# Moving the layer-0 bias addition into x from the Vector engine to accumulating DMAs on the GpSimd queue

A Trainium2 kernel in raw Bass, reviewed for correctness before it was run.

## The reference

~~~python
import numpy as np
import jax
import jax.numpy as jnp
def _softmax(x, axis=-1):
    return jax.nn.softmax(x, axis=axis)
def _gelu(x):
    return jax.nn.gelu(x, approximate=True)
def _silu(x):
    return jax.nn.silu(x)
def _sigmoid(x):
    return jax.nn.sigmoid(x)
def _layernorm(x, axis=-1, eps=1e-5):
    m = jnp.mean(x, axis=axis, keepdims=True)
    v = jnp.var(x, axis=axis, keepdims=True)
    return (x - m) / jnp.sqrt(v + eps)
def _scatter_add(tgt, idx, src, axis=0):
    return tgt.at[idx].add(src)
def _segment_sum(src, seg, n):
    return jax.ops.segment_sum(src, seg, n)
kernel_name = 'mk_adj_preln_d2_adj_128_8f1b4a'
def setup_inputs(seed: int = 0):
    np.random.seed(seed)
    _w = jnp.asarray
    def _rec_inputs():
        import jax
        import jax.numpy as jnp
        _gk = jax.random.key(seed)
        x = 7.22e-05 + 1 * jax.random.normal(jax.random.fold_in(_gk, 1), (16, 1024, 128), jnp.float32)
        _a = jax.random.bernoulli(jax.random.fold_in(_gk, 2), 0.015625, (1024, 1024))
        _a = jnp.logical_or(_a, jnp.eye(1024, dtype=bool))
        _af = _a.astype(jnp.float32)
        _af = _af * jax.random.uniform(jax.random.fold_in(_gk, 3), (1024, 1024), jnp.float32, 0.05, 1)
        adj = _af
        return x, adj
    x, adj = _rec_inputs()
    def _L0_gnn_setup():
        import jax, jax.numpy as jnp
        import numpy as np
        B, N, C_IN, C_OUT = (8, 8192, 128, 128)
        key = jax.random.key(seed)
        k1, k2, k3, k4 = jax.random.split(key, 4)
        stdv = 1.0 / np.sqrt(C_OUT)
        X = jax.random.normal(k1, (B, N, C_IN), dtype=jnp.float32)
        adj = jax.random.uniform(k2, (N, N), dtype=jnp.float32)
        weight = jax.random.uniform(k3, (C_IN, C_OUT), minval=-stdv, maxval=stdv, dtype=jnp.float32)
        bias = jax.random.uniform(k4, (C_OUT,), minval=-stdv, maxval=stdv, dtype=jnp.float32)
        return {'X': X, 'adj': adj, 'weight': weight, 'bias': bias}
    _L0_gnn_all = _L0_gnn_setup()
    _L0_gnn_in = {k: v for k, v in _L0_gnn_all.items() if k in ('weight', 'bias', )}
    del _L0_gnn_all
    def _L1_gnn_setup():
        import jax, jax.numpy as jnp
        import numpy as np
        B, N, D = (32, 1024, 128)
        TIME_STEP = 5
        key = jax.random.key(seed)
        ks = jax.random.split(key, 12)
        s2 = 1.0 / np.sqrt(2 * D)
        s1 = 1.0 / np.sqrt(D)
        return {'input': jax.random.normal(ks[0], (B, N, D), jnp.float32), 'in_matrix': jax.random.uniform(ks[1], (N, N), jnp.float32), 'out_matrix': jax.random.uniform(ks[2], (N, N), jnp.float32), 'w3_w': jax.random.normal(ks[3], (D, 2 * D), jnp.float32) * s2, 'w3_b': jnp.zeros((D,), jnp.float32), 'u3_w': jax.random.normal(ks[4], (D, D), jnp.float32) * s1, 'u3_b': jnp.zeros((D,), jnp.float32), 'w4_w': jax.random.normal(ks[5], (D, 2 * D), jnp.float32) * s2, 'w4_b': jnp.zeros((D,), jnp.float32), 'w5_w': jax.random.normal(ks[6], (D, 2 * D), jnp.float32) * s2, 'w5_b': jnp.zeros((D,), jnp.float32), 'u5_w': jax.random.normal(ks[7], (D, D), jnp.float32) * s1, 'u5_b': jnp.zeros((D,), jnp.float32), 'time_step': TIME_STEP}
    _L1_gnn_all = _L1_gnn_setup()
    _L1_gnn_in = {k: v for k, v in _L1_gnn_all.items() if k in ('w3_w', 'w3_b', 'u3_w', 'u3_b', 'w4_w', 'w4_b', 'w5_w', 'w5_b', 'u5_w', 'u5_b', )}
    del _L1_gnn_all
    return {
        "x": x,
        "adj": adj,
        "L0_gnn_weight": _L0_gnn_in["weight"],
        "L0_gnn_bias": _L0_gnn_in["bias"],
        "L1_gnn_w3_w": _L1_gnn_in["w3_w"],
        "L1_gnn_w3_b": _L1_gnn_in["w3_b"],
        "L1_gnn_u3_w": _L1_gnn_in["u3_w"],
        "L1_gnn_u3_b": _L1_gnn_in["u3_b"],
        "L1_gnn_w4_w": _L1_gnn_in["w4_w"],
        "L1_gnn_w4_b": _L1_gnn_in["w4_b"],
        "L1_gnn_w5_w": _L1_gnn_in["w5_w"],
        "L1_gnn_w5_b": _L1_gnn_in["w5_b"],
        "L1_gnn_u5_w": _L1_gnn_in["u5_w"],
        "L1_gnn_u5_b": _L1_gnn_in["u5_b"],
    }
def reference(x, adj, L0_gnn_weight, L0_gnn_bias, L1_gnn_w3_w, L1_gnn_w3_b, L1_gnn_u3_w, L1_gnn_u3_b, L1_gnn_w4_w, L1_gnn_w4_b, L1_gnn_w5_w, L1_gnn_w5_b, L1_gnn_u5_w, L1_gnn_u5_b):
    import jax
    import jax.numpy as jnp
    def _L0_gnn_ref(X, adj, weight, bias):
        import jax, jax.numpy as jnp
        import numpy as np
        B, N, C_IN, C_OUT = (8, 8192, 128, 128)
        support = jnp.einsum('bnc,co->bno', X, weight)
        out = jnp.einsum('nm,bmo->bno', adj, support)
        return out + bias
    def _L1_gnn_ref(input, in_matrix, out_matrix, w3_w, w3_b, u3_w, u3_b, w4_w, w4_b, w5_w, w5_b, u5_w, u5_b, time_step):
        import jax, jax.numpy as jnp
        import numpy as np
        B, N, D = (32, 1024, 128)
        TIME_STEP = 5
        def step(h, _):
            m_in = jnp.einsum('nm,bmd->bnd', in_matrix, h)
            m_out = jnp.einsum('nm,bmd->bnd', out_matrix, h)
            av = jnp.concatenate([m_in, m_out], axis=-1)
            u3 = h @ u3_w.T + u3_b
            z = jax.nn.sigmoid(av @ w3_w.T + w3_b + u3)
            r = jax.nn.sigmoid(av @ w4_w.T + w4_b + u3)
            hv = jnp.tanh(av @ w5_w.T + w5_b + (r * h @ u5_w.T + u5_b))
            h = (1.0 - z) * h + z * hv
            return (h, None)
        h, _ = jax.lax.scan(step, input, None, length=time_step)
        return h
    h = jnp.maximum(_layernorm(x, axis=-1), 0.0)
    x = x + _L0_gnn_ref(h, adj, L0_gnn_weight, L0_gnn_bias)
    h = jnp.maximum(_layernorm(x, axis=-1), 0.0)
    x = x + _L1_gnn_ref(h, adj, adj, L1_gnn_w3_w, L1_gnn_w3_b, L1_gnn_u3_w, L1_gnn_u3_b, L1_gnn_w4_w, L1_gnn_w4_b, L1_gnn_w5_w, L1_gnn_w5_b, L1_gnn_u5_w, L1_gnn_u5_b, 5)
    return x
_drawn_inputs = setup_inputs
def setup_inputs(seed=0):
    import zlib
    import numpy as np
    out = dict(_drawn_inputs(seed))
    spreads = {'L1_gnn_w3_b': (0.0, 0.1),
     'L1_gnn_u3_b': (0.0, 0.1),
     'L1_gnn_w4_b': (0.0, 0.8),
     'L1_gnn_w5_b': (0.0, 0.1),
     'L1_gnn_u5_b': (0.0, 0.1)}
    factors = {}
    for name, (base, spread) in spreads.items():
        noise = np.random.default_rng([zlib.crc32(name.encode()), seed]).standard_normal(out[name].shape)
        drawn = base * np.exp(spread * noise) if base else spread * noise
        out[name] = jnp.asarray(drawn.astype(out[name].dtype))
    for name, factor in factors.items():
        out[name] = (out[name] * factor).astype(out[name].dtype)
    return out
~~~

## The kernel before

This version passed the check below.

Parts that the change does not touch are left out, as marked.

~~~python
import concourse.bass as bass
from concourse import mybir
from contextlib import ExitStack
def gnn_kernel(nc, x, adj, w0, b0, w3, b3, u3, c3, w4, b4, w5, b5, u5, c5, out):
    F32 = mybir.dt.float32
    F16 = mybir.dt.float16
    I32 = mybir.dt.int32
    ACT = mybir.ActivationFunctionType
    ALU = mybir.AluOpType
    BATCHES, NODES, D = x.shape
    P = 128
    BLOCKS = NODES // P
    HALF = NODES // 2
    HB = BLOCKS // 2
    GROUPS = BATCHES // 4
    STEPS = 5
    END = STEPS - 1
    ROUNDS = 2 + 2 * STEPS
    EPS = 1e-5
    K_A0, K_S1, K_S2, K_A1, K_S3, K_B1, K_S4 = range(7)
    KS = 7
    STEP_ORDER = (K_A0, K_S1, K_S2, K_A1, K_S3, K_B1, K_S4)
    LAYER_ORDER = (K_A0, K_S1, K_S2, K_S3, K_A1, K_B1, K_S4)
    START_ORDER = (K_A0, K_A1, K_S1, K_S2, K_S3, K_B1, K_S4)
    PLACE = {K_A0: 0, K_A1: 1, K_B1: 3, K_S2: 4, K_S4: 5, K_S3: 6, K_S1: 7}
    QUARTERS = (0, 3, 2, 1)
    POS = {0: 0, 3: 1, 2: 2, 1: 3}
    SIDES = (slice(0, 4, 3), slice(1, 3))
    SCALE16 = 1024.0
    TOP_EXP = 12
    M_SCALE = 2.0 ** -21
    M_EXP = 10 - 21
    EXP_UNIT = float(1 << 23)
    LEAST_EXP = 37.0
    NEWTON_STEPS = 3
    MOMENT_OPS = 6 + 4 * NEWTON_STEPS
    RSQRT_GUESS = float(0x5F3759DF)
    x_dram = x.rearrange("n (p b) d -> p n (b d)", b=BLOCKS)
    out_dram = out.rearrange("n (p b) d -> p n (b d)", b=BLOCKS)
    adj_dram = adj.rearrange("(p b) m -> b p m", b=BLOCKS)
    ctx = ExitStack()
    with ctx:
        def sb(name, shape, dt=F32):
            return ctx.enter_context(nc.sbuf_tensor(name, shape, dt))
        def two(name, shape, dt=F32):
            return [sb(f"{name}_{s}", shape, dt) for s in range(2)]
        def bank(name):
            return ctx.enter_context(nc.psum_tensor(name, [P, HALF], F32))
        def sem(name):
            return ctx.enter_context(nc.semaphore(name))
        t_hi = sb("t_hi", [P, KS, HB, HALF], F16)
        t_lo = sb("t_lo", [P, KS, HB, HALF], F16)
        area = sb("area", [P, 4, 4, HALF])
        adj_in = area[:, :, :, :].rearrange("p a q n -> p (a q n)").rearrange("p (b m) -> p b m", b=BLOCKS)
        h = [area[:, 0, :, :], area[:, 1, :, :]]
        z = area[:, 2, :, :]
        state_sum = z
        ident = sb("ident", [P, P])
        ones = sb("ones", [P, P])
        block_max = sb("block_max", [P, BLOCKS])
        tops = sb("tops", [P, 2])
        top_diag = sb("top_diag", [P, 2, P])
# ... lines 63 to 69 left out
        GATES, CAND = range(2)
# ... lines 71 to 76 left out
        BZ, BR, BV = range(3)
        bias_in = sb("bias_in", [P, 5])
        bias = sb("bias", [P, 3])
        b0_rows = sb("b0_rows", [P, D])
        h16_hi = two("h16_hi", [P, 4, HALF], F16)
        h16_lo = two("h16_lo", [P, 4, HALF], F16)
# ... lines 83 to 94 left out
        w_in = w_room[:, 6 * D:12 * D].rearrange("p (k d) -> p k d", d=D)
        xr = [sb(f"xr{k}", [P, 2 * BLOCKS, D])[:, :, :] for k in range(3)]
        xr.append(area[:, 3, :, :].rearrange("p q n -> p (q n)").rearrange("p (b d) -> p b d", d=D))
        ysc = sb("ysc", [P, 2 * BLOCKS, D])
        m_hi = sb("m_hi", [P, 4, HALF], F16)
        m_lo = sb("m_lo", [P, 4, HALF], F16)
# ... lines 101 to 104 left out
        rh_lo = sb("rh_lo", [P, 4, HALF], F16)
        stats = two("stats", [P, 2 * BLOCKS, 6])
        mean = two("mean", [P, 2 * BLOCKS])
        gap = two("gap", [P, 2 * BLOCKS])
        rstd = two("rstd", [P, 2 * BLOCKS])
        var_eps = two("var_eps", [P, 2 * BLOCKS])
        newton = two("newton", [P, 2 * BLOCKS])
        shift = two("shift", [P, 2 * BLOCKS])
        ps_a, ps_b, ps_c = bank("ps_a"), bank("ps_b"), bank("ps_c")
        ps_u = [bank(f"ps_u{k}") for k in range(3)]
        ps_v = [bank(f"ps_v{k}") for k in range(2)]
        U_BANK = {0: ps_u[0], 3: ps_u[1], 2: ps_u[2], 1: ps_u[0]}
        V_BANK = {0: ps_v[0], 3: ps_v[1], 2: ps_v[0], 1: ps_v[1]}
        L_BANK = {0: ps_v[0], 3: ps_v[1], 2: ps_u[0], 1: ps_u[1]}
        END_BANK = {0: ps_u[0], 3: ps_u[1], 2: ps_u[2], 1: ps_a}
        ps_adj = ps_u + ps_v
        P_BANK = {K_A0: ps_a, K_S1: ps_c, K_S2: ps_a, K_A1: ps_b, K_S3: ps_a, K_B1: ps_a, K_S4: ps_c}
        OPENS = (K_A0, K_S1, K_A1)
        w0_in = sem("w0_in")
        weights_in = sem("weights_in")
        biases_in = sem("biases_in")
        b0_in = sem("b0_in")
        adj_in_done = [sem(f"adj_in_done{k}") for k in range(BLOCKS)]
        ident_done = sem("ident_done")
        top_op = sem("top_op")
# ... lines 130 to 164 left out
        cand_ready = sem("cand_ready")
        y_ready = [sem(f"y_ready{layer}") for layer in range(2)]
        n_hi_done = [sem(f"n_hi_done{layer}") for layer in range(2)]
        c_done = sem("c_done")
# ... lines 169 to 183 left out
        h_first_done = sem("h_first_done")
        x_biased = sem("x_biased")
        moment_asked = sem("moment_asked")
        moment_op = [sem(f"moment_op{layer}") for layer in range(2)]
# ... lines 188 to 191 left out
        def rows(t, b0_, k0):
            return t[:, b0_:b0_ + HB, :].rearrange("p b (q k) -> p b q k", k=BLOCKS)[:, :, :, k0:k0 + HB]
        A11, A12 = rows(adj_in, 0, 0), rows(adj_in, 0, HB)
        A21, A22 = rows(adj_in, HB, 0), rows(adj_in, HB, HB)
        T_ROWS = {K_A0: A11, K_A1: A12, K_S4: A22, K_S1: A11, K_S2: t2_rows, K_S3: A21, K_B1: A12}
        T_ORDER = (K_A0, K_A1, K_S4, K_S1, K_S2, K_S3, K_B1)
        T_RANK = {k: n for n, k in enumerate(T_ORDER)}
        T_SUMMED = {K_S1: 1, K_S2: 2, K_S3: 3, K_B1: 4}
# ... lines 200 to 222 left out
        def n_sum(p, t, slot):
            return 2 * END * p + 2 * t + slot
        def n_layer(p, slot):
            return 2 * p + slot
        def g_step(p, t, slot):
# ... lines 228 to 238 left out
        def steps_ahead(p, t, slot, dt, to_slot):
            return t == dt and slot == to_slot and not final(p)
        def moments(e, p, layer, slot):
            n, op = n_layer(p, slot), moment_op[layer]
            c = MOMENT_OPS * n
            st, v, t, r, g = stats[slot], var_eps[slot], newton[slot], rstd[slot], gap[slot]
# ... lines 245 to 247 left out
            e.wait_ge(stats_done[layer], n + 1)
            e.tensor_tensor(mean[slot][:, :], st[:, :, 1], st[:, :, 4], op=ALU.add)
            e.tensor_tensor(g[:, :], st[:, :, 1], st[:, :, 4], op=ALU.subtract)
            e.tensor_tensor(v[:, :], st[:, :, 2], st[:, :, 5], op=ALU.add).then_inc(op, 1)
            e.wait_ge(op, c + 1)
            e.tensor_tensor(g[:, :], g[:, :], g[:, :], op=ALU.mult)
            e.tensor_scalar(mean[slot][:, :], mean[slot][:, :], -0.5, None, ALU.mult)
            e.tensor_scalar(v[:, :], v[:, :], 1.0 / D, EPS, ALU.mult, ALU.add).then_inc(op, 1)
            wait_apart(2)
            e.tensor_scalar(g[:, :], g[:, :], 0.25, None, ALU.mult).then_inc(op, 1)
            e.wait_ge(op, c + 3)
            e.tensor_tensor(v[:, :], v[:, :], g[:, :], op=ALU.add).then_inc(op, 1)
            wait_apart(4)
            e.tensor_scalar(r[:, :].bitcast(I32), v[:, :].bitcast(I32), -0.5, RSQRT_GUESS, ALU.mult, ALU.add)
            e.tensor_scalar(g[:, :], v[:, :], 0.5, None, ALU.mult).then_inc(op, 1)
            for k in range(NEWTON_STEPS):
# ... lines 264 to 268 left out
                wait_apart(4 * k + 7)
                e.tensor_scalar(t[:, :], t[:, :], -last_by, 1.5 * last_by, ALU.mult, ALU.add).then_inc(op, 1)
                e.wait_ge(op, c + 4 * k + 8)
                e.tensor_tensor(r[:, :], r[:, :], t[:, :], op=ALU.mult).then_inc(op, 1)
# ... lines 273 to 295 left out
        def _(sp):
            def batches(p, slot):
                return slice(4 * p + 2 * slot, 4 * p + 2 * slot + 2)
            def load_x(p, slot):
                n = n_layer(p, slot)
                if n == 3:
                    sp.wait_ge(t_lo_done, KS * HB)
                if n >= 4:
                    sp.wait_ge(stored[n % 4], 16 * (n // 4))
                sp.dma_start(xr[n % 4].rearrange("p (n b) d -> p n (b d)", n=2),
                             x_dram[:, batches(p, slot), :]).then_inc(x_loaded[n % 4], 16)
            def store(p, slot):
                n = n_layer(p, slot)
                sp.wait_ge(out_ready, 2 * n + 2)
                sp.dma_start(out_dram[:, batches(p, slot), :],
                             xr[n % 4].rearrange("p (n b) d -> p n (b d)", n=2)
                             ).then_inc(stored[n % 4], 16)
            def turn(p, t, slot, g):
# ... lines 314 to 349 left out
            def turn_first(p, slot):
                n = n_layer(p, slot)
                if p > 0:
                    for k in range(2):
# ... lines 354 to 361 left out
            load_x(0, 0)
            for b in range(BLOCKS):
                sp.dma_start(adj_in[:, b, :], adj_dram[b, :, :]).then_inc(adj_in_done[b], 16)
            load_x(0, 1)
# ... lines 366 to 394 left out
            store(GROUPS - 1, 0)
            n = n_layer(GROUPS - 1, 1)
            for q in QUARTERS:
                sp.wait_ge(out_ready, 2 * n + 1 + POS[q])
                sp.dma_start(out_dram[:, BATCHES - 2 + q // 2, (q % 2) * HB * D:(q % 2 + 1) * HB * D],
                             flat(quarter(xr[n % 4], q))).then_inc(stored[n % 4], 16)
            for k in range(4):
                sp.wait_ge(stored[k], 16 * (GROUPS // 2 + (3 if n % 4 == k else 0)))
        @block.gpsimd
        def _(pool):
            pool.memset(ones[:, :], 1.0)
            pool.memset(ident[:, :], 0.0).then_inc(ident_done, 1)
            pool.wait_ge(ident_done, 1)
            pool.affine_select(out=ident[:, :], in_=ident[:, :], compare_op=ALU.not_equal, fill=1.0, base=0,
                               pattern=[[-1, P]], channel_multiplier=1).then_inc(ident_done, 1)
            def scale_weights():
                pool.wait_ge(top_ready, 1)
                pool.wait_ge(w_maxed, 1)
                nc.gpsimd.tensor_scalar(w_max[:, 3:5], w_max[:, 3:5], 1.0 / SCALE16, None, ALU.mult)
                nc.gpsimd.tensor_scalar(w_max[:, 0:3], w_max[:, 0:3], m_inv[:, :], 1.0, ALU.mult, ALU.mult
                                        ).then_inc(w_op, 1)
                pool.wait_ge(w_op, 1)
                nc.gpsimd.tensor_scalar(w_max[:, 1:2], w_max[:, 1:2], w_max[:, 0:1], None, ALU.max)
                nc.gpsimd.tensor_scalar(w_max[:, 2:3], w_max[:, 2:3], w_max[:, 4:5], None, ALU.max
                                        ).then_inc(w_op, 1)
                pool.wait_ge(w_op, 2)
                nc.gpsimd.tensor_scalar(w_max[:, 1:2], w_max[:, 1:2], w_max[:, 3:4], None, ALU.max).then_inc(w_op, 1)
                pool.wait_ge(w_op, 3)
                nc.gpsimd.tensor_scalar(w_exp[:, :], w_max[:, 1:3].bitcast(I32), 1.0 / EXP_UNIT, LEAST_EXP,
                                        ALU.mult, ALU.max).then_inc(w_op, 1)
                pool.wait_ge(w_op, 4)
                nc.gpsimd.tensor_scalar(w_scale[:, :].bitcast(I32), w_exp[:, :], -EXP_UNIT,
                                        (254 + TOP_EXP) * EXP_UNIT, ALU.mult, ALU.add)
                nc.gpsimd.tensor_scalar(w_inv[:, :].bitcast(I32), w_exp[:, :], EXP_UNIT, -TOP_EXP * EXP_UNIT,
                                        ALU.mult, ALU.add).then_inc(w_op, 1)
                pool.wait_ge(w_op, 5)
                for w, by, also in ((WZR, GATES, m_inv[:, :]), (WR, GATES, m_inv[:, :]), (WV, CAND, m_inv[:, :]),
                                    (UZR, GATES, 1.0 / SCALE16), (UV, CAND, 1.0 / SCALE16)):
                    last = nc.gpsimd.tensor_scalar(w_raw[:, w, :], w_raw[:, w, :], w_scale[:, by:by + 1], also,
                                                   ALU.mult, ALU.mult)
                last.then_inc(w_scaled, 1)
            for slot in range(2):
                moments(pool, 0, 0, slot)
            scale_weights()
            for slot in range(2):
                moments(pool, 0, 1, slot)
            for p in range(1, GROUPS):
                for layer in range(2):
                    for slot in range(2):
                        moments(pool, p, layer, slot)
        @block.tensor
        def _(pe):
            pe.wait_ge(ident_done, 2)
            def transpose_rows(k, js=range(HB)):
                for j in js:
                    unit = HB * T_RANK[k] + j
                    if k in T_SUMMED:
                        pe.wait_ge(t_sum_done, T_SUMMED[k])
                    else:
                        pe.wait_ge(adj_in_done[j + (HB if k == K_S4 else 0)], 16)
                    if unit >= len(ps_adj):
                        pe.wait_ge(t_hi_done, unit - len(ps_adj) + 1)
                        pe.wait_ge(t_lo_done, unit - len(ps_adj) + 1)
                    for i in range(HB):
                        last = nc.tensor.transpose(ps_adj[unit % len(ps_adj)][:, i * P:(i + 1) * P],
                                                   T_ROWS[k][:, j, :, i], ident[:, :])
                    last.then_inc(adjT_done, 1)
            def transpose_weights():
                pe.wait_ge(w_scaled, 1)
                for k in range(1, 6):
                    last = nc.tensor.transpose(ps_u[k // 5][:, (k - 1) % 4 * D:((k - 1) % 4 + 1) * D],
                                               w_raw[:, k, :], ident[:, :])
                last.then_inc(wT_done, 1)
            def block_product(k, a_hi, a_lo, js=range(HB)):
                opens, o = k in OPENS, P_BANK[k]
                for j in js:
                    for n, (a, b) in enumerate(((a_hi, t_hi), (a_hi, t_lo), (a_lo, t_hi))):
                        last = nc.tensor.matmul(o[:, :], a[:, PLACE[k], j, :], b[:, k, j, :],
                                                start=(opens and j == 0 and n == 0), stop=(j == HB - 1 and n == 2),
                                                skip_group_check=not opens)
                if js[-1] == HB - 1:
                    last.then_inc(prod_done, 1)
            def bank_free(g, k):
                if k == K_A0 and g > 0:
                    pe.wait_ge(m_lo_done, 4 * (g - 1) + 1 + POS[2])
# ... lines 480 to 491 left out
            def layer_product(p, slot, k, js=range(HB)):
                n = n_layer(p, slot)
                if js[0] == 0:
                    bank_free(g_layer(p, slot), k)
# ... lines 496 to 506 left out
            def step_product(p, t, slot, k):
                bank_free(g_step(p, t, slot), k)
                if t == 0:
                    n = n_layer(p, slot)
                    pe.wait_ge(n_hi_done[1], split_count(n, k))
                    pe.wait_ge(n_lo_done[1], split_count(n, k))
# ... lines 513 to 540 left out
            def layer_out(p, slot, q):
                g, n = g_layer(p, slot), n_layer(p, slot)
                pe.wait_ge(m_hi_done, 4 * g + POS[q] + 1)
                pe.wait_ge(m_lo_done, 4 * g + POS[q] + 1)
# ... lines 545 to 595 left out
            def step(p, t, slot):
# ... lines 597 to 616 left out
                if before is not None:
                    pe.wait_ge(x1_ready, 4 * n_layer(*before) + 4)
                if s > 0:
                    pe.wait_ge(z_ready, 4 * s)
# ... lines 621 to 649 left out
        def _(act):
# ... lines 651 to 658 left out
            for n, v in enumerate((b3, c3, b4, b5, c5)):
                act.dma_start(bias_in[:, n:n + 1], v.rearrange("(d a) -> d a", a=1)).then_inc(biases_in, 16)
            act.dma_start(b0_rows[:, :], b0.partition_broadcast(P)).then_inc(b0_in, 16)
            def round_rows(k):
                for j in range(HB):
# ... lines 664 to 676 left out
            def ysc_free(p, layer, slot):
                if layer == 0 and slot == 0 and p > 0:
                    act.wait_ge(n_lo_done[1], 4 * n_layer(p - 1, 1) + 4)
                elif layer == 0 and slot == 1:
                    act.wait_ge(n_lo_done[0], 4 * n_layer(p, 0) + 4)
                elif layer == 1 and slot == 0:
                    act.wait_ge(n_lo_done[0], 4 * n_layer(p, 1) + 4)
                elif layer == 1 and slot == 1:
                    act.wait_ge(n_lo_done[1], 4 * n_layer(p, 0) + 4)
            def normalise(p, layer, slot, quarters=range(4)):
                n = n_layer(p, slot)
                act.wait_ge(moment_op[layer], MOMENT_OPS * (n + 1))
                if quarters[0] == 0:
                    ysc_free(p, layer, slot)
                source = xr[n % 4]
                for q in quarters:
                    for b in range(HB * q, HB * (q + 1)):
                        last = nc.scalar.activation(ysc[:, b, :], source[:, b, :], ACT.Relu,
                                                    bias=shift[slot][:, b:b + 1], scale=rstd[slot][:, b:b + 1])
                    last.then_inc(y_ready[layer], 1)
            def round_n(p, layer, slot, part):
                n, dest = n_layer(p, slot), (ny_hi, nx_hi)[layer]
                rows4 = ysc[:, :, :].rearrange("p (q b) d -> p q (b d)", q=4)
                dest8 = dest[:, :, :, :].rearrange("p k b d -> p k (b d)")
                if part < 2:
                    act.wait_ge(y_ready[layer], 4 * n + 2 * part + 2)
                else:
                    act.wait_ge(n_sum_done[layer], 4 * n + part + 1)
# ... lines 705 to 922 left out
        def _(dve):
            def block_top(b):
                dve.wait_ge(adj_in_done[b], 16)
                last = nc.vector.tensor_reduce(block_max[:, b:b + 1], adj_in[:, b, :], axis=mybir.AxisListType.X,
                                               op=ALU.max, apply_absolute_value=True)
                if b == BLOCKS - 1:
                    last.then_inc(top_op, 1)
            def top_factors():
# ... lines 931 to 949 left out
                nc.vector.tensor_scalar(top_inv[:, :].bitcast(I32), top_exp[:, :], EXP_UNIT, -TOP_EXP * EXP_UNIT,
                                        ALU.mult, ALU.add).then_inc(top_op, 1)
                nc.vector.tensor_scalar(top_scale[:, :].bitcast(I32), top_exp[:, :], -EXP_UNIT,
                                        (254 + TOP_EXP) * EXP_UNIT, ALU.mult, ALU.add)
                dve.wait_ge(top_op, 7)
                nc.vector.tensor_scalar(m_inv[:, :], top_inv[:, 0:1], 2.0 ** -M_EXP, None, ALU.mult)
# ... lines 956 to 975 left out
                    nc.vector.scalar_tensor_tensor(
                        out=t_lo[part], in0=ps_adj[unit % len(ps_adj)][:, :].rearrange("p (i q) -> p i q", q=P),
                        scalar=top_scale[:, 0:1], in1=t_hi[part], op0=ALU.mult, op1=ALU.subtract
                        ).then_inc(t_lo_done, 1)
            def sum_weights():
                dve.wait_ge(weights_in, 5 * 16)
                nc.vector.tensor_add(w_raw[:, WZR:WV + 1, :], w_in[:, 0:6:2, :], w_in[:, 1:6:2, :]
                                     ).then_inc(w_sum, 1)
                dve.wait_ge(w_sum, 1)
                nc.vector.tensor_sub(w_raw[:, WZR, :], w_raw[:, WZR, :], w_raw[:, WR, :]).then_inc(w_sum, 1)
                dve.wait_ge(w_sum, 2)
                nc.vector.tensor_reduce(w_max[:, :], w_raw[:, WZR:UV + 1, :], axis=mybir.AxisListType.X, op=ALU.max,
                                        apply_absolute_value=True).then_inc(w_maxed, 1)
            def sum_biases():
                dve.wait_ge(biases_in, 5 * 16)
                nc.vector.tensor_add(bias[:, BZ:BZ + 1], bias_in[:, 0:1], bias_in[:, 1:2])
                nc.vector.tensor_add(bias[:, BR:BR + 1], bias_in[:, 2:3], bias_in[:, 1:2])
                nc.vector.tensor_add(bias[:, BV:BV + 1], bias_in[:, 3:4], bias_in[:, 4:5]).then_inc(bias_done, 1)
            def rest_weights():
                dve.wait_ge(w_hi_done, 1)
                nc.vector.scalar_tensor_tensor(out=w_lo[:, L0, :], in0=w_raw[:, L0, :], scalar=top_scale[:, 1:2],
                                               in1=w_hi[:, L0, :], op0=ALU.mult, op1=ALU.subtract
                                               ).then_inc(w_lo_done, 1)
            def rest_turned_weights():
                dve.wait_ge(w_hi_done, 2)
                nc.vector.tensor_sub(w_lo[:, 1:5, :].rearrange("p k d -> p (k d)"), ps_u[0][:, :],
                                     w_hi[:, 1:5, :].rearrange("p k d -> p (k d)"))
                nc.vector.tensor_sub(w_lo[:, 5, :], ps_u[1][:, 0:D], w_hi[:, 5, :]).then_inc(w_lo_done, 1)
            def statistics0(p, slot):
                n = n_layer(p, slot)
                source = xr[n % 4]
                dve.wait_ge(x_loaded[n % 4], 16 * (n // 4 + 1))
                for b in range(2 * BLOCKS):
                    last = nc.vector.bn_stats(stats[slot][:, b, :], source[:, b, :])
                last.then_inc(stats_done[0], 1)
            def bias_x(p, slot):
                n = n_layer(p, slot)
                dve.wait_ge(b0_in, 16)
                dve.wait_ge(y_ready[0], 4 * n + 4)
                nc.vector.tensor_add(xr[n % 4], xr[n % 4], b0_rows[:, :].unsqueeze(1).to_broadcast([P, 2 * BLOCKS, D])
                                     ).then_inc(x_biased, 1)
            def layer_sum(p, slot):
                n = n_layer(p, slot)
                x1 = xr[n % 4]
                dve.wait_ge(x_biased, n + 1)
                def quarter_stats(q):
                    dve.wait_ge(x1_ready, 4 * n + POS[q] + 1)
                    for b in range(HB * q, HB * (q + 1)):
                        last = nc.vector.bn_stats(stats[slot][:, b, :], x1[:, b, :])
                    if POS[q] == 3:
                        last.then_inc(stats_done[1], 1)
                for k, q in enumerate(QUARTERS):
                    dve.wait_ge(l0_done, 4 * n + POS[q] + 1)
                    nc.vector.scalar_tensor_tensor(out=flat(quarter(x1, q)), in0=L_BANK[q][:, :], scalar=l0_inv[:, :],
                                                   in1=flat(quarter(x1, q)), op0=ALU.mult, op1=ALU.add
                                                   ).then_inc(x1_ready, 1)
                    if k > 0:
                        quarter_stats(QUARTERS[k - 1])
                quarter_stats(QUARTERS[3])
            def rest_n(p, layer, slot, part):
                n, hi, lo = n_layer(p, slot), (ny_hi, nx_hi)[layer], (ny_lo, nx_lo)[layer]
                rows4 = ysc[:, :, :].rearrange("p (q b) d -> p q (b d)", q=4)
                hi8 = hi[:, :, :, :].rearrange("p k b d -> p k (b d)")
                lo8 = lo[:, :, :, :].rearrange("p k b d -> p k (b d)")
                dve.wait_ge(n_hi_done[layer], 4 * n + part + 1)
                n_place_free(dve, p, layer, slot, part)
                at = ((slice(0, 2), slice(0, 2)), (slice(3, 4), slice(3, 4)) if layer == 0 else
                      (slice(2, 4), slice(2, 4)), (slice(0, 4, 3), slice(4, 8, 3)), (slice(1, 3), slice(5, 7)))[part]
                nc.vector.tensor_sub(lo8[:, at[1], :], rows4[:, at[0], :], hi8[:, at[1], :]
                                     ).then_inc(n_lo_done[layer], 1)
            def sum_n(p, layer, slot, parts=range(2)):
                n, done = n_layer(p, slot), n_sum_done[layer]
                a0, a1, b0_, b1 = (flat(quarter(ysc, q)) for q in range(4))
                if 0 in parts:
                    dve.wait_ge(n_lo_done[layer], 4 * n + 2)
                    if layer == 0:
                        dve.wait_ge(y_ready[0], 4 * n + 4)
                    nc.vector.tensor_add(b1, b0_, b1).then_inc(done, 1)
                    nc.vector.tensor_sub(b0_, a0, b0_).then_inc(done, 1)
                if 1 in parts:
# ... lines 1056 to 1116 left out
            def output(p, slot, high, batch):
                n = n_layer(p, slot)
                x1 = xr[n % 4][:, BLOCKS * batch:BLOCKS * (batch + 1), :].rearrange("p b d -> p (b d)")
                part = (n16_hi if high else n16_lo)[slot][:, 2 * batch:2 * batch + 2, :, :].rearrange("p q b d -> p (q b d)")
                dve.wait_ge((end_hi_in if high else end_lo_in)[batch], 2 * 16 * (n + 1))
                if high:
                    dve.wait_ge(out_lo_ready, 2 * n + batch + 1)
                nc.vector.scalar_tensor_tensor(out=x1, in0=part, scalar=1.0 / SCALE16, in1=x1, op0=ALU.mult,
                                               op1=ALU.add).then_inc(out_ready if high else out_lo_ready, 1)
            def layer(p, slot):
                g = g_layer(p, slot)
                if p == 0 and slot == 0:
                    statistics0(0, 0)
                    for b in range(BLOCKS):
                        block_top(b)
                    top_factors()
                    rest_rows(K_A0)
                    rest_n(0, 0, 0, 0)
                    rest_n(0, 0, 0, 1)
                    rest_rows(K_A1)
                    sum_n(0, 0, 0)
                    sum_rows(K_S2)
                    rest_rows(K_S4)
                    rest_n(0, 0, 0, 2)
                    rest_n(0, 0, 0, 3)
                    rest_rows(K_S1)
                    sum_rows(K_S3)
                    statistics0(0, 1)
                    rest_weights()
                    rest_rows(K_S2)
                    sum_rows(K_B1)
                    rest_rows(K_S3)
                    sum_weights()
                    rest_rows(K_B1)
                    sum_m(g, 0, START_ORDER)
                    rest_m(g, 0)
                    sum_m(g, 3, START_ORDER)
                    rest_n(0, 0, 1, 0)
                    rest_m(g, 3)
                    rest_m(g, 2)
                    rest_n(0, 0, 1, 1)
                    sum_n(0, 0, 1)
                    sum_m(g, 1, START_ORDER)
                    rest_n(0, 0, 1, 2)
                    rest_m(g, 1)
                    sum_biases()
                    rest_turned_weights()
                    rest_n(0, 0, 1, 3)
                elif p == 0:
                    bias_x(0, 0)
                    layer_sum(0, 0)
                    sum_m(g, 0, LAYER_ORDER)
                    sum_m(g, 3, LAYER_ORDER)
                    rest_m(g, 0)
                    rest_m(g, 3)
                    rest_n(0, 1, 0, 0)
                    rest_n(0, 1, 0, 1)
                    rest_m(g, 2)
                    sum_m(g, 1, LAYER_ORDER)
                    rest_m(g, 1)
                    sum_n(0, 1, 0)
                    rest_n(0, 1, 0, 2)
                else:
                    t, other = (END, 0) if slot == 1 else (END - 1, 1)
                    s, e = n_step(p - 1, t, other), n_sum(p - 1, t, other)
                    if slot == 1:
                        rest_n(p, 0, 1, 2)
                    new_state(s, other, 0)
                    if slot == 1:
                        rest_n(p, 0, 1, 3)
                    new_state(s, other, 1)
                    rest_h16(s, other, 0)
                    rest_h16(s, other, 1)
                    if slot == 1:
                        bias_x(p, 1)
                    sum_m(g, 0, LAYER_ORDER)
                    sum_m(g, 3, LAYER_ORDER)
                    rest_m(g, 0)
                    rest_m(g, 3)
                    if slot == 0:
                        sum_state(e, s, other, 0)
                    rest_m(g, 2)
                    if slot == 0:
                        sum_state(e, s, other, 1)
                        sum_state(e, s, other, 2)
                    sum_m(g, 1, LAYER_ORDER)
                    if slot == 0:
                        sum_state(e, s, other, 3)
                    rest_m(g, 1)
                    if slot == 0:
                        rest_s(e, 0)
            def step(p, t, slot):
                g, s, before = g_step(p, t, slot), n_step(p, t, slot), layer_before(p, t, slot)
                other, first0, first1 = 1 - slot, t == 0 and slot == 0, t == 0 and slot == 1
                if before is None:
                    before_t = t if slot == 1 else (t - 1) % STEPS
                    before_p = p if s % (2 * STEPS) > 0 else p - 1
                    sums = before_t < END
                    e = n_sum(before_p, before_t, other)
                    if first1:
                        rest_n(p, 1, 1, 2)
                    new_state(s - 1, other, 0)
                    new_state(s - 1, other, 1)
                    if t == 0:
                        rest_n(p, 1, slot, 3)
                    if sums:
                        sum_state(e, s - 1, other, 0)
                    rest_h16(s - 1, other, 0)
                    if sums:
                        for k in range(1, 4):
                            sum_state(e, s - 1, other, k)
                    rest_h16(s - 1, other, 1)
                else:
                    sums = False
                    if t == 0:
                        rest_n(p, 1, 0, 3)
                        bias_x(0, 1)
                    if t == END and slot == 0:
                        rest_s(n_sum(p, END - 1, 1), 1)
                        bias_x(p + 1, 0)
                    if t == END and slot == 1:
                        for high in (False, True):
                            for batch in range(2):
                                output(p, 0, high, batch)
                    layer_sum(*before)
                    if t == END and slot == 0:
                        rest_n(p + 1, 0, 1, 0)
                        rest_n(p + 1, 0, 1, 1)
                if t == 0:
                    first_h(p, slot)
                sum_m(g, 0)
                if sums:
                    rest_s(e, 0)
                rest_m(g, 0)
                sum_m(g, 3)
                if sums:
                    rest_s(e, 1)
                rest_m(g, 3)
                if steps_ahead(p, t, slot, END, 0):
                    sum_n(p + 1, 0, 1, [0])
                rest_m(g, 2)
                if t == 0:
                    dve.wait_ge(h_first_done, 2 * n_layer(p, slot) + 2)
                times_h(s, slot, 0)
                times_h(s, slot, 3)
                if steps_ahead(p, t, slot, END, 1):
                    rest_n(p + 1, 1, 0, 0)
                if first0 and p > 0:
                    rest_n(p, 1, 1, 0)
                rest_rh(s, 0)
                sum_m(g, 1)
                rest_rh(s, 3)
                rest_m(g, 1)
                if steps_ahead(p, t, slot, END, 0):
                    sum_n(p + 1, 0, 1, [1])
# ... lines 1272 to 1312 left out
            all_rounds(layer, step)
            s, n = n_step(GROUPS - 1, END, 1), n_layer(GROUPS - 1, 1)
            new_state(s, 1, 0)
            new_state(s, 1, 1)
            for q in QUARTERS:
                dve.wait_ge(end_done, POS[q] + 1)
                x1 = flat(quarter(xr[n % 4], q))
                nc.vector.scalar_tensor_tensor(out=x1, in0=END_BANK[q][:, :], scalar=1.0 / SCALE16, in1=x1,
                                               op0=ALU.mult, op1=ALU.add).then_inc(out_ready, 1)
_INS = ["x", "adj", "L0_gnn_weight", "L0_gnn_bias", "L1_gnn_w3_w", "L1_gnn_w3_b", "L1_gnn_u3_w", "L1_gnn_u3_b",
        "L1_gnn_w4_w", "L1_gnn_w4_b", "L1_gnn_w5_w", "L1_gnn_w5_b", "L1_gnn_u5_w", "L1_gnn_u5_b"]
def kernel(**inputs):
# ... lines 1325 to 1330 left out
    for name in _INS:
        a = _np.ascontiguousarray(inputs[name])
        arrays[f"in_{name}_dram"] = a
        args.append(nc.dram_tensor(f"in_{name}_dram", a.shape, _mybir.dt.from_np(a.dtype), kind="ExternalInput").ap())
    shape = inputs["x"].shape
    args.append(nc.dram_tensor("out_0_dram", shape, _mybir.dt.float32, kind="ExternalOutput").ap())
# ... lines 1337 to 1340 left out
~~~

## The change

The change takes the addition of the layer-0 bias row to the x buffers off the busy Vector engine. Each `bias_x(p, slot)` becomes one GpSimd-queue DMA that broadcasts `b0_rows` and accumulates it into `xr[n % 4]`. The GpSimd program is reordered so that both slots of a group get their bias between the layer-0 and layer-1 moment computations. `layer_sum` still waits on `x_biased`, now counted in units of 16 per transfer.

~~~diff
--- before.py
+++ after.py
@@ -432,17 +432,28 @@
                                     (UZR, GATES, 1.0 / SCALE16), (UV, CAND, 1.0 / SCALE16)):
                     last = nc.gpsimd.tensor_scalar(w_raw[:, w, :], w_raw[:, w, :], w_scale[:, by:by + 1], also,
                                                    ALU.mult, ALU.mult)
                 last.then_inc(w_scaled, 1)
+            def bias_x(p, slot):
+                n = n_layer(p, slot)
+                pool.wait_ge(b0_in, 16)
+                pool.wait_ge(y_ready[0], 4 * n + 4)
+                pool.dma_start(xr[n % 4], b0_rows[:, :].unsqueeze(1).to_broadcast([P, 2 * BLOCKS, D]),
+                               accum_op=ALU.add).then_inc(x_biased, 16)
             for slot in range(2):
                 moments(pool, 0, 0, slot)
+            bias_x(0, 0)
             scale_weights()
+            bias_x(0, 1)
             for slot in range(2):
                 moments(pool, 0, 1, slot)
             for p in range(1, GROUPS):
-                for layer in range(2):
-                    for slot in range(2):
-                        moments(pool, p, layer, slot)
+                for slot in range(2):
+                    moments(pool, p, 0, slot)
+                for slot in range(2):
+                    bias_x(p, slot)
+                for slot in range(2):
+                    moments(pool, p, 1, slot)
         @block.tensor
         def _(pe):
             pe.wait_ge(ident_done, 2)
             def transpose_rows(k, js=range(HB)):
@@ -1007,18 +1018,12 @@
                 dve.wait_ge(x_loaded[n % 4], 16 * (n // 4 + 1))
                 for b in range(2 * BLOCKS):
                     last = nc.vector.bn_stats(stats[slot][:, b, :], source[:, b, :])
                 last.then_inc(stats_done[0], 1)
-            def bias_x(p, slot):
-                n = n_layer(p, slot)
-                dve.wait_ge(b0_in, 16)
-                dve.wait_ge(y_ready[0], 4 * n + 4)
-                nc.vector.tensor_add(xr[n % 4], xr[n % 4], b0_rows[:, :].unsqueeze(1).to_broadcast([P, 2 * BLOCKS, D])
-                                     ).then_inc(x_biased, 1)
             def layer_sum(p, slot):
                 n = n_layer(p, slot)
                 x1 = xr[n % 4]
-                dve.wait_ge(x_biased, n + 1)
+                dve.wait_ge(x_biased, 16 * (n + 1))
                 def quarter_stats(q):
                     dve.wait_ge(x1_ready, 4 * n + POS[q] + 1)
                     for b in range(HB * q, HB * (q + 1)):
                         last = nc.vector.bn_stats(stats[slot][:, b, :], x1[:, b, :])
@@ -1162,9 +1167,8 @@
                     sum_biases()
                     rest_turned_weights()
                     rest_n(0, 0, 1, 3)
                 elif p == 0:
-                    bias_x(0, 0)
                     layer_sum(0, 0)
                     sum_m(g, 0, LAYER_ORDER)
                     sum_m(g, 3, LAYER_ORDER)
                     rest_m(g, 0)
@@ -1186,10 +1190,8 @@
                         rest_n(p, 0, 1, 3)
                     new_state(s, other, 1)
                     rest_h16(s, other, 0)
                     rest_h16(s, other, 1)
-                    if slot == 1:
-                        bias_x(p, 1)
                     sum_m(g, 0, LAYER_ORDER)
                     sum_m(g, 3, LAYER_ORDER)
                     rest_m(g, 0)
                     rest_m(g, 3)
@@ -1229,12 +1231,10 @@
                 else:
                     sums = False
                     if t == 0:
                         rest_n(p, 1, 0, 3)
-                        bias_x(0, 1)
                     if t == END and slot == 0:
                         rest_s(n_sum(p, END - 1, 1), 1)
-                        bias_x(p + 1, 0)
                     if t == END and slot == 1:
                         for high in (False, True):
                             for batch in range(2):
                                 output(p, 0, high, batch)
~~~

## The check

The check is the build for the chip, then a run in the instruction-level simulator with its race detector on. The run must end, and the outputs must be finite and agree with the reference within bounds. The ways it can end:

A. it passes
B. a data race: two accesses to the same memory (SBUF, PSUM or DRAM) that nothing orders, a PSUM bank conflict among them
C. a semaphore race: a wait that different increments can meet, or an increment or clear that is not ordered with a wait and can change what the wait sees
D. deadlock or hang: instructions wait on each other for ever, whether the build finds the cycle, the simulator stops, or the run times out
E. NaN or inf turns up in an output or on the way
F. wrong values: finite, but they differ from the reference by more than the check allows
G. a read of memory that was never written or still holds another tile's data, or an access out of bounds
H. the build refuses the kernel: no space, an operand or instruction that the hardware rules do not allow, or a check of the builder such as low-precision accumulation
I. the chip stops the program with an error

## The review, before the run

**x_biased: counting and ordering (least trusted).** Before, `x_biased` was raised by 1 from one in-order engine, so `n + 1` could only mean that additions 0..n were done. Now each `bias_x` ends in `.then_inc(x_biased, 16)` on a DMA, and `layer_sum` does `dve.wait_ge(x_biased, 16 * (n + 1))`. The totals agree: GROUPS = 4, so there are eight transfers, a final count of 128, and a largest wait of 16 * 8. What matters is which transfers can supply the count.

Take p = 0.
- `bias_x(0, 0)` is issued after `y_ready[0]` reaches 4. GpSimd does not wait for that DMA to land before it issues `bias_x(0, 1)`.
- It runs `scale_weights()` and issues `bias_x(0, 1)` once `y_ready[0]` reaches 8.
- `normalise(0, 0, 1)` needs only its moments and `n_lo_done[0] >= 4`. Neither depends on the first bias transfer or on `layer_sum(0, 0)`.
- On the Vector engine, `rest_n(0, 0, 1, 1)` comes before `layer_sum(0, 0)`. So the second DMA can be issued before the wait for 16 is reached.

The wait for 16 can therefore be met by, for example, 12 increments from transfer 0 and 4 from transfer 1. The Trainium skill's DMA page says that each participating engine posts its own +1, that a shared queue does not order completions, and that two transfers in flight need separate semaphores.

For p >= 1 the two calls are adjacent in `for slot in range(2): bias_x(p, slot)`. The second is held only by `y_ready[0] >= 4 * (2p + 1) + 4`, and `ysc_free` for layer 0 slot 1 asks only for `n_lo_done[0]` of slot 0. The wait for 16 * (2p + 1) is open in the same way.

The rest of the kernel avoids this pattern. It has `adj_in_done[b]` per block, `x_loaded[n % 4]` and `stored[n % 4]` per buffer, and `weights_in` is awaited only at its full total.

The odd-n wait is sound. It needs both transfers of the group. The next group's first transfer follows `moments(pool, p, 1, 1)`, which needs `stats_done[1]` from `layer_sum(p, 1)`.

**Data in xr.** If the count is met early, `layer_sum`'s `scalar_tensor_tensor` reads and writes `x1` while the accumulate may still be pending. That data race follows from the semaphore fault. Earlier accesses are closed: load → `statistics0` → `stats_done` → moments → `normalise` → `y_ready[0] >= 4n + 4` → DMA. The layer-0 reads are complete by then. A later reload of the buffer waits on `stored`.

**b0_rows.** It is written once, GpSimd waits `b0_in >= 16`, and it is only read afterwards. Safe.

**Deadlock.**
- `bias_x(0, 0)` ahead of `scale_weights()` needs only layer-0 slot-0 normalisation, which does not use scaled weights.
- `bias_x(0, 1)` ahead of the layer-1 moments needs `normalise(0, 0, 1)`. The Vector engine's slot-1 `rest_n` parts already force that before `layer_sum(0, 0)`.
- For p >= 1, `normalise(p, 1, 0)` waits `n_lo_done[0] >= 4 * n_layer(p, 1) + 4`. Layer-0 slot 1 is therefore always normalised before the layer-1 moments are used.
- `rest_n(p + 1, 0, 1, 0)` directly follows `layer_sum` in the END step, so `statistics0` of slot 1 already precedes that `layer_sum`. No cycle found.

**Build rules.** Accumulation is SWDGE-only per the skill, and this DMA is issued from GpSimd. Both sides are fp32 [128, 16, 128]. A step of 0 in the source is allowed, and the destination names each element once. Rows are 512 bytes, about 128 data write descriptors per engine. No SBUF or semaphore is added.

**Numerics.** The same fp32 addition of x and b0 is performed once per element. No new rounding and no uninitialised read.

**Timing versus ordering.** In a timed run the first transfer probably lands long before its wait, so values would likely be right. A race detector judges ordering, and no line orders transfer 2p + 1 after the wait for 16 * (2p + 1). The remaining route to a pass is a detector that treats same-queue DMA completions as FIFO.

Chances: A 21%, B 9%, C 61%, D 3%, E 0.5%, F 1%, G 0.5%, H 3.5%, I 0.5%.

Forecast: C

## The result

The version failed with a semaphore race.

~~~text
SemaphoreRace: DVE (I-15011) waits for semaphore $197 x_biased >= 16, which can be met by Pool (I-1628) (incremented it to 16) and also by Pool (I-1651) (incremented it to 32): on hardware the wait may pass after either.
~~~

## The repair

A later version passed the same check. Against the failing version:

~~~diff
--- before.py
+++ after.py
@@ -176,19 +176,19 @@
         zdiff_done = sem("zdiff_done")
         h_ready = sem("h_ready")
         x1_ready = sem("x1_ready")
         out_lo_ready = sem("out_lo_ready")
         out_ready = sem("out_ready")
         stats_done = [sem(f"stats_done{layer}") for layer in range(2)]
         n_sum_done = [sem(f"n_sum_done{layer}") for layer in range(2)]
         n_lo_done = [sem(f"n_lo_done{layer}") for layer in range(2)]
         h_first_done = sem("h_first_done")
-        x_biased = sem("x_biased")
+        x_biased = [sem(f"x_biased{k}") for k in range(2)]
         moment_asked = sem("moment_asked")
         moment_op = [sem(f"moment_op{layer}") for layer in range(2)]
         def quarter(t, q):
             return t[:, HB * q:HB * (q + 1), :]
         def flat(t):
             return t.rearrange("p b d -> p (b d)")
         def rows(t, b0_, k0):
             return t[:, b0_:b0_ + HB, :].rearrange("p b (q k) -> p b q k", k=BLOCKS)[:, :, :, k0:k0 + HB]
         A11, A12 = rows(adj_in, 0, 0), rows(adj_in, 0, HB)
@@ -432,19 +432,19 @@
                                     (UZR, GATES, 1.0 / SCALE16), (UV, CAND, 1.0 / SCALE16)):
                     last = nc.gpsimd.tensor_scalar(w_raw[:, w, :], w_raw[:, w, :], w_scale[:, by:by + 1], also,
                                                    ALU.mult, ALU.mult)
                 last.then_inc(w_scaled, 1)
             def bias_x(p, slot):
                 n = n_layer(p, slot)
                 pool.wait_ge(b0_in, 16)
                 pool.wait_ge(y_ready[0], 4 * n + 4)
                 pool.dma_start(xr[n % 4], b0_rows[:, :].unsqueeze(1).to_broadcast([P, 2 * BLOCKS, D]),
-                               accum_op=ALU.add).then_inc(x_biased, 16)
+                               accum_op=ALU.add).then_inc(x_biased[slot], 16)
             for slot in range(2):
                 moments(pool, 0, 0, slot)
             bias_x(0, 0)
             scale_weights()
             bias_x(0, 1)
             for slot in range(2):
                 moments(pool, 0, 1, slot)
             for p in range(1, GROUPS):
                 for slot in range(2):
@@ -1016,19 +1016,19 @@
                 n = n_layer(p, slot)
                 source = xr[n % 4]
                 dve.wait_ge(x_loaded[n % 4], 16 * (n // 4 + 1))
                 for b in range(2 * BLOCKS):
                     last = nc.vector.bn_stats(stats[slot][:, b, :], source[:, b, :])
                 last.then_inc(stats_done[0], 1)
             def layer_sum(p, slot):
                 n = n_layer(p, slot)
                 x1 = xr[n % 4]
-                dve.wait_ge(x_biased, 16 * (n + 1))
+                dve.wait_ge(x_biased[slot], 16 * (p + 1))
                 def quarter_stats(q):
                     dve.wait_ge(x1_ready, 4 * n + POS[q] + 1)
                     for b in range(HB * q, HB * (q + 1)):
                         last = nc.vector.bn_stats(stats[slot][:, b, :], x1[:, b, :])
                     if POS[q] == 3:
                         last.then_inc(stats_done[1], 1)
                 for k, q in enumerate(QUARTERS):
                     dve.wait_ge(l0_done, 4 * n + POS[q] + 1)
                     nc.vector.scalar_tensor_tensor(out=flat(quarter(x1, q)), in0=L_BANK[q][:, :], scalar=l0_inv[:, :],
~~~

## Why

**The fault.** One semaphore counts two DMAs that can be in flight together. Each call of `bias_x` on GpSimd ends in `.then_inc(x_biased, 16)`, and `layer_sum` opens with `dve.wait_ge(x_biased, 16 * (n + 1))`.

The wait for 16 occurs only at n = 0, so it belongs to `layer_sum(0, 0)`. The GpSimd program calls `bias_x(0, 0)`, then `scale_weights()`, then `bias_x(0, 1)`. With no other increments of `x_biased`, the increment "to 16" is the first call's and the increment "to 32" is the second's. These are the two Pool instructions in the message.

**Why nothing separates them.** Between the two calls GpSimd waits for `b0_in`, `y_ready[0]` and what `scale_weights()` needs. It does not wait there for the first transfer to land or for `layer_sum(0, 0)` to pass its wait.

The second call needs `y_ready[0] >= 8`. That comes from normalising slot 1, which `ysc_free` holds only for `n_lo_done[0] >= 4`. On the Vector engine, `sum_weights()` and `rest_n(0, 0, 1, 1)` both precede `layer_sum(0, 0)`. So everything the second transfer needs can be true before the Vector engine reaches the wait.

The DMA page of the Trainium skill says that the 16 is made of separate +1 writes by engines that finish independently. A count of 16 may then be 12 from the first transfer and 4 from the second, with part of `xr[0]` still without its bias.

Before the change the increment was 1 and came from the Vector engine itself. `bias_x(0, 1)` stood after `layer_sum(0, 0)` in that engine's program, so the counter could not run ahead. Moving the work to another queue and issuing both slots early removed that order.

**The repair.** Three edits act together.
- `x_biased = [sem(f"x_biased{k}") for k in range(2)]` gives each slot its own counter.
- `.then_inc(x_biased[slot], 16)` sends each transfer to its slot's counter.
- `dve.wait_ge(x_biased[slot], 16 * (p + 1))` matches one transfer per group and slot. With GROUPS = 4 each counter ends at 64.

Keeping the old `16 * (n + 1)` with two counters would ask for as much as 128 and never finish (not run).

This is a cure, not a silencer. On one slot's counter the next increment comes from `bias_x(p + 1, slot)`. In the GpSimd program that call follows `moments(pool, p, 1, slot)`, which waits `stats_done[1] >= n + 1`. That count is raised in `layer_sum(p, slot)`, after its `x_biased` wait. So the next transfer of a slot cannot be issued until the previous wait on that counter has passed.

Nothing in the repair is unrelated. It keeps the accumulating DMA, its broadcast source, the new GpSimd order and the factor of 16, so none of these by itself makes the check fail.

**Not settled.** The message names only the first pair. The printed lines leave the same opening for the even n of later groups, where the two calls are adjacent, but most of the Scalar engine's program is left out and no message shows it. Nor is it shown whether the checker would have gone on to report a data race on `xr`, or whether the simulated values were right.

## On a chip

It can do harm on a chip: the wait may pass on a mixture of increments, so `layer_sum` may read x without the bias, or the late accumulate may overwrite its result. This rests on the same DMA page, which reports stale data on trn2 from two DMAs sharing one semaphore and says that nothing holds the bytes between an accumulate's read and its write, so that another DMA's write landing there is lost. That a Vector-engine write, as here, is lost in the same way is inferred. How often this kernel's timing would hit it is not shown.

## The review in hindsight

The review named the fault, the wait and the letter. The deciding step was to ask which transfers can supply the count, rather than stopping at the matching totals of 128. It then looked for anything that holds back `bias_x(0, 1)` and found only `y_ready[0]` and `scale_weights()`, neither of which depends on the first transfer landing. Placing `rest_n(0, 0, 1, 1)` before `layer_sum(0, 0)` in the Vector engine's program showed that the second DMA may be out before the wait is reached.

It also separated even from odd n correctly. The odd wait needs the full total of everything issued so far, and the next transfer is held by `moments(pool, p, 1, 1)`. The same chain through `stats_done[1]` is what makes the repaired per-slot counters sound.

The 21% left for a pass rested on a detector that would treat DMAs of one queue as completing in order. The message rules that out for this pair.

## What to carry to other kernels

When work moves from a compute engine to a DMA queue, a counter that was sound because one in-order engine raised it must be examined again. For each wait of 16 * k, check whether transfer k + 1, or any later one on that semaphore, can be issued before the wait has passed; matching totals do not answer this. If it can, and its issuer does not wait for the earlier transfers to land, one cure is to give each in-flight slot its own semaphore, rescale the wait to that slot's own count, and find the line that holds back the slot's next transfer until the wait has passed.
